# Transformer macaron layer: routed expert feed-forward around causal multi-head attention

A Trainium2 kernel in raw Bass, and a series of changes to it. Each change is traced through the code, then its result is given.

The kernel normalises and gates tokens, routes them to experts, and adds expert outputs through gathers and accumulating scatters, with a causal attention block that uses the same gate code. In `attention_block`, each batch loops over four groups of four heads; the sync engine stacks high and low parts of queries and keys into three buffers of `sq` and `sk`, and the tensor engine first forms scores for the row maxima. The negated maxima then go into row `ROWS` of `sq`, opposite a row of ones in `sk`, so the second score matmul subtracts them before the scalar engine's exponential. In this block PSUM banks are handed round in rings of two or three slots, and hand-written semaphores order the engines, the set-up writes and the transfers.

## The inputs

The reference program's inputs, by name, type and shape:

~~~text
L0_attn_x: float32 [4, 1024, 256]
L0_attn_W1: float32 [256, 768]
L0_attn_b1: float32 [768]
L0_attn_Wp: float32 [256, 256]
L0_attn_bp: float32 [256]
L0_ffn_gate_w: float32 [256, 8]
L0_ffn_w1: float32 [8, 256, 1024]
L0_ffn_w2: float32 [8, 1024, 256]
~~~

## The kernel

This version passes the check below. Parts that the changes do not touch are left out, as marked.

~~~python
from contextlib import ExitStack
import concourse.bass as bass
from concourse import mybir
ALU = mybir.AluOpType
ACT = mybir.ActivationFunctionType
AX = mybir.AxisListType
F32 = mybir.dt.float32
F32R = mybir.dt.float32r
BF16 = mybir.dt.bfloat16
F16 = mybir.dt.float16
I32 = mybir.dt.int32
U32 = mybir.dt.uint32
P = 128
BANK = 512
LN_EPS = 1e-5
PROB_BITS = 30
ds = bass.ds
class Shapes:
    def __init__(self, x, gate_w, w1):
        self.B, self.T, self.C = x.shape
        self.E = gate_w.shape[1]
        self.H = w1.shape[2]
# ... lines 23 to 34 left out
    def __init__(self, sem, depth):
        self.sem, self.depth = sem, depth
    def start(self, eng):
        eng.sem_inc(self.sem, self.depth)
    def wait_free(self, eng, k):
        eng.wait_ge(self.sem, k + 1)
    def emptied(self, ins):
        ins.then_inc(self.sem, 1)
    def wait_emptied(self, eng, k):
        eng.wait_ge(self.sem, k + 1 + self.depth)
class Chain:
    def __init__(self, eng, sem, base=0):
        self.eng, self.sem, self.base, self.n = eng, sem, base, 0
    def did(self, ins):
        ins.then_inc(self.sem, 1)
        self.n += 1
    def settle(self):
        self.eng.wait_ge(self.sem, self.base + self.n)
    def pause(self):
        self.settle()
        self.eng.sem_inc(self.sem, 1)
        self.n += 1
class Moments:
    DVE_STEPS = 3
# ... lines 59 to 67 left out
class Gate(Moments):
    DVE_STEPS = Moments.DVE_STEPS + 4
    def __init__(self, s, sb, sem, turn, score, tag, xT=None):
        super().__init__(s, sb, sem, tag)
        self.turn, self.score = turn, score
        self.row = sb(f"row{tag}", [P, s.TT, s.ROW], F32)
        self.xT = xT if xT is not None else sb(f"xT{tag}", [P, s.KC, s.T], F32)[:]
        self.top = sb(f"top{tag}", [P, s.TT], F32)
        self.sub = sb(f"sub{tag}", [P, s.TT, s.E], F32)
        self.ex = sb(f"ex{tag}", [P, s.TT, s.E], F32)
        self.tot = sb(f"tot{tag}", [P, s.TT], F32)
        self.inv = sb(f"inv{tag}", [P, s.TT], F32)
# ... lines 80 to 98 left out
def gate_rstd(g, pool, b, power):
    pool.wait_ge(g.var_ready, b + 1)
    pool.tensor_tensor(g.rstd[:], g.ve[:], power[:], ALU.pow).then_inc(g.rstd_ready, 1)
# ... lines 102 to 134 left out
def gate_exp(g, act, b):
    act.wait_ge(g.sub_ready, b + 1)
    act.activation(g.ex[:], g.sub[:], ACT.Exp).then_inc(g.ex_ready, 1)
def gate_softmax_front(g, dve, chain, b):
    s = g.s
# ... lines 140 to 144 left out
def gate_softmax_back(g, dve, chain, b, prob):
    s = g.s
    dve.wait_ge(g.ex_ready, b + 1)
    chain.did(dve.tensor_reduce(g.tot[:], g.ex[:], AX.X, ALU.add))
    chain.settle()
    chain.did(dve.reciprocal(g.inv[:], g.tot[:]))
    chain.settle()
    chain.did(dve.tensor_tensor(g.row[:, :, s.C:s.ROW], g.ex[:],
                                g.inv[:].unsqueeze(2).to_broadcast([P, s.TT, s.E]), ALU.mult))
    chain.settle()
# ... lines 155 to 161 left out
def gate_start(g, eng):
    eng.sem_inc(g.table_out, 16)
    eng.sem_inc(g.score_ready, 1)
    g.turn_ring.start(eng)
def norm_block(nc, s, c, x, table, acc, prob):
    with ExitStack() as ctx:
        sb = lambda n, sh, d: ctx.enter_context(nc.sbuf_tensor(n, sh, d))
        sem = c.sem
        turn = ctx.enter_context(nc.psum_tensor("turn_n", [P, 2, BANK], F32))
        score = ctx.enter_context(nc.psum_tensor("score_n", [P, s.TT, s.E], F32))
# ... lines 172 to 177 left out
        def _(sp):
            gate_start(g, sp)
            sp.dma_start(xin[:], xv[0]).then_inc(x_loaded, 16)
            sp.dma_start(c.gate[:], c.gate_w.rearrange("(k p) e -> p k e", p=P)).then_inc(c.gate_in, 16)
            sp.dma_start(acc, x.rearrange("b t c -> (b t) c")).then_inc(acc_init, 16)
            with sp.Fori(0, s.B - 1) as b:
                sp.wait_ge(g.row_ready, b + 1)
                sp.dma_start(xin[:], xv[b + 1]).then_inc(x_loaded, 16)
                gate_table(g, sp, b, table)
            gate_table(g, sp, s.B - 1, table)
            sp.wait_ge(acc_init, 16)
            sp.wait_ge(g.table_out, 16 * (s.B + 1))
        @block.gpsimd
        def _(pool):
            make_constants(nc, c, s, pool)
            with pool.Fori(0, s.B) as b:
                gate_rstd(g, pool, b, c.power)
        @block.tensor
        def _(pe):
            pe.wait_ge(c.made, c.MADE)
            pe.wait_ge(c.gate_in, 16)
            with pe.Fori(0, s.B) as b:
                gate_turn(g, pe, b, c.ident)
                gate_score(g, pe, b, c.gate)
        @block.scalar
        def _(act):
            with act.Fori(0, s.B) as b:
                gate_copy(g, act, b)
                gate_exp(g, act, b)
        @block.vector
        def _(dve):
            dve.wait_ge(c.made, c.MADE)
            convert_constants(nc, c, dve)
            with dve.Fori(0, s.B) as b:
                chain = Chain(dve, g.dve, b * g.DVE_STEPS)
                dve.wait_ge(x_loaded, 16 * (b + 1))
                gate_stats(g, dve, chain, xin)
                gate_rows(g, dve, b, xin)
                gate_softmax_front(g, dve, chain, b)
                gate_softmax_back(g, dve, chain, b, prob)
                assert chain.n == g.DVE_STEPS
class Constants:
    def __init__(self, nc, ctx, s, gate_w):
        sb = lambda n, sh, d: ctx.enter_context(nc.sbuf_tensor(n, sh, d))
        self.sem = lambda n: ctx.enter_context(nc.semaphore(n))
# ... lines 223 to 244 left out
    MADE = 10
# ... lines 246 to 273 left out
def route_block(nc, s, c, prob, index, tag):
    B, E, TT, BE = s.B, s.E, s.TT, s.BE
    with ExitStack() as ctx:
        sb = lambda n, sh, d: ctx.enter_context(nc.sbuf_tensor(n + tag, sh, d))
        ps = lambda n, sh: ctx.enter_context(nc.psum_tensor(n + tag, sh, F32))
# ... lines 279 to 296 left out
        def spread(v):
            return v.rearrange("p (b e) -> p b e", b=B).unsqueeze(2).to_broadcast([P, B, TT, E])
# ... lines 299 to 302 left out
        def running(pe, mask):
            for t in range(TT):
                for before in range(t):
                    pe.matmul(run[:, t, :], c.ones[:], mask[:, :, before, :], start=(before == 0), stop=False)
                last = pe.matmul(run[:, t, :], c.upto[:], mask[:, :, t, :], start=(t == 0), stop=True)
            return last
        block = ctx.enter_context(nc.Block())
# ... lines 310 to 359 left out
        def _(pe):
            hot_ring.start(pe)
            with pe.Fori(0, PROB_BITS) as k:
                pe.wait_ge(tried, k + 1)
                totals(pe, over).then_inc(counted, 1)
            pe.wait_ge(tried, PROB_BITS + 1)
            totals(pe, over)
            running(pe, equal).then_inc(counted, 1)
            pe.wait_ge(tried, PROB_BITS + 2)
            running(pe, fits).then_inc(counted, 1)
            with pe.Fori(0, E) as e:
                for b in range(B):
                    pe.wait_ge(hot_ready, e * B + b + 1)
                    for h in range(s.SH):
                        for t in range(TT):
                            last = pe.matmul(lists[:, ds(e * s.ST + b * s.SH + h, 1)],
                                             hot[:, b % 2, t, h * P:(h + 1) * P], c.tok[:, t:t + 1],
                                             start=(t == 0), stop=(t == TT - 1))
                    hot_ring.emptied(last)
def experts_block(nc, s, c, w1, w2, table, acc, index, tag):
    J, KC, Q, U, C, H = s.J, s.KC, s.Q, s.U, s.C, s.H
    W = Q * P
    WP = KC * H // J
    FIRST, LOOP = 2, 4
    LOOPS = (U - 2 * FIRST) // LOOP
    with ExitStack() as ctx:
        sb = lambda n, sh, d: ctx.enter_context(nc.sbuf_tensor(n + tag, sh, d))
        ps = lambda n, sh: ctx.enter_context(nc.psum_tensor(n + tag, sh, F32))
# ... lines 388 to 414 left out
        def dma_total(u, k):
            return 8 * Q * (u - k % 2) + 16 * Q
        def added_total(u, k):
            return dma_total(u, k) + 16 * Q
        def splits(u, k):
            return (J // 2) * (u - k % 2) + J
        def expert(u, k):
            return u // 2 if isinstance(u, int) else (u - k % 2) // 2
        def piece(weights_in, hi, lo, k, j):
            flat = lambda v: v.rearrange("p a b -> p (a b)")[:, j * WP:(j + 1) * WP]
            return flat(weights_in[:]), flat(hi[:, k]), flat(lo[:, k])
# ... lines 426 to 433 left out
        def hold(pool, sem, value):
            pool.wait_ge(sem, value)
            pool.sem_inc(pool_steps, 1)
        def known(u):
            return isinstance(u, int)
        def at_least(u, least):
            return u >= least if isinstance(u, int) else least <= FIRST
        def before(u, end):
            return u < end if isinstance(u, int) else True
        block = ctx.enter_context(nc.Block())
        @block.sync
        def _(sp):
            w1_v = w1.rearrange("e (k p) h -> e p k h", p=P)
            w2_v = w2.rearrange("e (j p) n -> e p j n", p=P)
            sp.dma_start(w1_in[:], w1_v[0]).then_inc(w1_loaded, 16)
            sp.dma_start(w2_in[:], w2_v[0]).then_inc(w2_loaded, 16)
            with sp.Fori(0, s.E - 1) as e:
                sp.wait_ge(w1_ready, J * (e + 1))
                sp.dma_start(w1_in[:], w1_v[e + 1]).then_inc(w1_loaded, 16)
                sp.wait_ge(w2_ready, J * (e + 1))
                sp.dma_start(w2_in[:], w2_v[e + 1]).then_inc(w2_loaded, 16)
        @block.gpsimd
        def _(pool):
            down_ring.start(pool)
            act_ring.start(pool)
            up_ring.start(pool)
            turn_ring.start(pool)
            def gather(u, k, reused=True):
                if at_least(u, 2):
                    pool.wait_ge(added[k % 2], added_total(u - 4, k))
                pool.tensor_copy(lists[:, k % 4, :], index[:, ds(u * Q, Q)]).then_inc(list_ready, 1)
                if reused:
                    pool.wait_ge(turned, KC * (u - 1))
                    pool.wait_ge(gained, u - 1)
                hold(pool, list_ready, u + 1)
                for q in range(Q):
                    pool.indirect_dma_start(rows[:, k % 2, q, :], None, table,
                                            bass.IndirectOffsetOnAxis(lists[:, k % 4, q:q + 1], 0)
                                            ).then_inc(gathered[k % 2], 16)
            def add(u, k):
                pool.wait_ge(added[k % 2], added_total(u - 2, k))
                for q in range(Q):
                    hold(pool, down_ring.sem, Q * u + q + 1 + down_ring.depth)
                    pool.indirect_dma_start(acc, bass.IndirectOffsetOnAxis(lists[:, k % 4, q:q + 1], 0),
                                            y[:, k % 2, q, :], None, compute_op=ALU.add
                                            ).then_inc(added[k % 2], 16)
            def body(u, k):
                if before(u, U - 2):
                    gather(u + 2, (k + 2) % LOOP)
                if at_least(u, 1):
                    add(u - 1, (k - 1) % LOOP)
            for k in range(2):
                pool.dma_start(y[:, k, 0, :], acc[0:P, :]).then_inc(added[k], 16 * Q)
                gather(k, k, reused=False)
            steps(pool, body)
            add(U - 1, (U - 1) % LOOP)
            for k in range(2):
                pool.wait_ge(added[k], added_total(U - 2 + k, k))
# ... lines 492 to 535 left out
        def _(act):
            def rows_hi(u, k, reused=True):
                if reused:
                    act.wait_ge(up_done, J * (u - 1))
                for kc in range(KC):
                    act.wait_ge(turned, KC * u + kc + 1)
                    act.activation(xT_hi[:, k % 2, kc, :], turn[:, kc, :], ACT.Copy).then_inc(xs_hi_ready, 1)
            def w1_piece(e, eb, j):
                act.wait_ge(w1_loaded, 16 * (e + 1))
                whole, hi, _ = piece(w1_in, w1_hi, w1_lo, eb, j)
                act.activation(hi, whole, ACT.Copy).then_inc(w1_hi_ready, 1)
            def w2_piece(e, eb, j):
                act.wait_ge(w2_loaded, 16 * (e + 1))
                whole, hi, _ = piece(w2_in, w2_hi, w2_lo, eb, j)
                act.activation(hi, whole, ACT.Copy).then_inc(w2_hi_ready, 1)
            def body(u, k):
                if before(u, U - 1):
                    rows_hi(u + 1, (k + 1) % LOOP, reused=at_least(u, 1))
                for j in range(J):
                    act.wait_ge(up_done, J * u + j + 1)
                    act_ring.wait_free(act, J * u + j)
                    up_ring.emptied(act.activation(act_f[:, j % 2, :], up[:, j % 4, :], ACT.Gelu))
                    if before(u, U - 2):
                        e = expert(u, k) + 1
                        if k % 2 == 0:
                            w1_piece(e, (k // 2 + 1) % 2, j)
                        else:
                            if j == 0 and at_least(u, 2):
                                act.wait_ge(down_done, Q * (u - 1))
                            w2_piece(e, (k // 2 + 1) % 2, j)
            for j in range(J):
                w1_piece(0, 0, j)
            for j in range(J):
                w2_piece(0, 0, j)
            rows_hi(0, 0, reused=False)
            steps(act, body)
        @block.vector
        def _(dve):
            def rows_lo(u, k, reused=True):
                for kc in range(KC):
                    dve.wait_ge(xs_hi_ready, KC * u + kc + 1)
# ... lines 577 to 598 left out
            def body(u, k):
                if before(u, U - 1):
                    rows_lo(u + 1, (k + 1) % LOOP, reused=not (known(u) and u < 3))
                for j in range(J):
                    if j == 0 and not (known(u) and u < 2):
                        dve.wait_ge(down_done, Q * (u - 1))
                    up_ring.wait_emptied(dve, J * u + j)
# ... lines 606 to 619 left out
            steps(dve, body)
            scale(U - 1, (U - 1) % LOOP)
class Slots:
    def __init__(self, ring, filled, order, b):
        assert len(order) % ring.depth == 0, len(order)
        self.ring, self.filled, self.order, self.base = ring, filled, order, b * len(order)
    def fill(self, pe, what):
        k = self.order.index(what)
        self.ring.wait_free(pe, self.base + k)
        return k % self.ring.depth
    def take(self, eng, what):
        k = self.order.index(what)
        eng.wait_ge(self.filled, self.base + k + 1)
        return k % self.ring.depth
    def wait_emptied(self, eng, what):
        self.ring.wait_emptied(eng, self.base + self.order.index(what))
def attention_block(nc, s, c, x1, W1, b1, Wp, bp, x2, table, prob):
    B, T, C, TT, KC = s.B, s.T, s.C, s.TT, s.KC
    NH, G, D = 16, 4, 16
    HG = NH // G
    PART = 3 * D
    ROWS = 4 * D
    STACKING = 16 * (2 * 4 * G + 1)
    VW = D + 1
    HALF = BANK
    HT = HALF // P
    SCALE = 1.0 / D ** 0.5
    NS = 3
    SETS = [(half, kt) for half in range(2) for kt in range(HT * (half + 1))]
    N = len(SETS)
    MAXES = [(h, qt, k0, min(k0 + BANK, (qt + 1) * P))
             for h in range(G) for qt in range(TT) for k0 in range(0, (qt + 1) * P, BANK)]
    PER_SET = 5
    def maxes(i):
        return MAXES[PER_SET * i:PER_SET * (i + 1)]
    def end_of(half):
        return HT - 1 if half == 0 else N - 1
    def steps():
        for hg in range(HG):
            for i in range(N):
                yield hg, i, ((hg - 1, 1) if i == 2 and hg else (hg, 0) if i == HT + 2 else None)
    TURNS = [(ch, half) for ch in range(KC) for half in range(2)]
    A_ORDER = [("x", n) for n in TURNS]
    for hg in range(HG):
        A_ORDER += [("qk", hg, half) for half in range(2)]
# ... lines 665 to 672 left out
        if out:
            A_ORDER += [("out", out)]
    A_ORDER += [("out", (HG - 1, 1))] + [("att", n) for n in TURNS] + [("proj", t) for t in range(TT)] + [("score",)]
    B_ORDER = [(hg, i, h) for hg in range(HG) for i in range(N) for h in range(G)]
    O_ORDER = [("out", (hg, half)) for hg in range(HG) for half in range(2)] + [("row", n) for n in TURNS]
    with ExitStack() as ctx:
        sb = lambda n, sh, d: ctx.enter_context(nc.sbuf_tensor(n + "_a", sh, d))
        ps = lambda n, sh: ctx.enter_context(nc.psum_tensor(n + "_a", sh, F32))
        sem = lambda n: c.sem(n + "_a")
        bankA, bankB, bankO = ps("bankA", [P, 3, BANK]), ps("bankB", [P, 3, BANK]), ps("bankO", [P, 2, BANK])
        gsb = lambda n, sh, d: ctx.enter_context(nc.sbuf_tensor(n, sh, d))
        m1 = Moments(s, gsb, c.sem, "_x1")
        xin = sb("xin", [P, TT, C], F32)
        att = sb("att", [P, TT, C], F32)
        xT_hi, xT_lo = sb("aT_hi", [P, KC, T], F32R), sb("aT_lo", [P, KC, T], F32R)
        wqk_hi, wqk_lo = (sb(n, [P, KC, HG, P], F32R) for n in ("wqk_hi", "wqk_lo"))
        wv_hi, wv_lo = (sb(n, [P, KC, NH, D], F32R) for n in ("wv_hi", "wv_lo"))
        wp_hi, wp_lo = (sb(n, [P, KC, C], F32R) for n in ("wp_hi", "wp_lo"))
        bqk = sb("bqk", [P, HG], F32)
        bv = sb("bv", [P, NH, D], F32)
        bo = sb("bo", [P, C], F32)
        qk_hi, qk_lo = (sb(n, [P, 2, T], F32R) for n in ("qk_hi", "qk_lo"))
        sq, sk = (sb(n, [P, NS, G, T], F32R) for n in ("sq", "sk"))
        val = sb("val", [P, TT, NH * VW + 16], F32)
        ex = sb("expo", [P, 2, G, BANK], F32)
        g = Gate(s, gsb, c.sem, None, None, "_a", xT=ex[:, 0].rearrange("p (k h) q -> p k (h q)", k=KC))
        oT = sb("oT", [P, T], F32)
        tops = sb("tops", [P, G, TT, 2], F32)
        ntop = sb("ntop", [P, G * TT], F32)
        ntopT = sb("ntopT", [G * TT, P], F32R)
        inv = sb("invs", [P, 2, HT, G], F32)
        A_filled, B_filled, O_filled = sem("A_filled"), sem("B_filled"), sem("O_filled")
        ringA, ringB, ringO = Ring(sem("A_free"), 3), Ring(sem("B_free"), 3), Ring(sem("O_free"), 2)
        w_loaded, w_hi_ready, w_ready, b_loaded, filled, padded = (
            sem(n) for n in ("w_loaded", "w_hi_ready", "w_ready", "b_loaded", "filled", "padded"))
        x_loaded, an_ready, hi_ready = (sem(n) for n in ("x_loaded", "an_ready", "hi_ready"))
        stacked, top_in = [sem(f"stacked{k}") for k in range(NS)], [sem(f"top_in{k}") for k in range(NS)]
        ntop_ready, masked, ex_used = (sem(n) for n in ("ntop_ready", "masked", "ex_used"))
        att_dve, att_ready, pool_steps, biased, x2_ready, x2_out = (
            sem(n) for n in ("att_dve", "att_ready", "pool_steps", "biased", "x2_ready", "x2_out"))
        HI_PER = 2 * len(TURNS) + 2 * HG
        DIAG = 2 * HT
        def slots(b):
            return (Slots(ringA, A_filled, A_ORDER, b), Slots(ringB, B_filled, B_ORDER, b),
                    Slots(ringO, O_filled, O_ORDER, b))
        def turns(hg, b):
            return b * len(range(hg % NS, HG, NS)) + hg // NS + 1
        def cols(i):
            half, kt = SETS[i]
            return max(kt - HT * half, 0) * P
        def crosses(i):
            half, kt = SETS[i]
            return kt + 1 if kt >= HT * half else 0
        flat = g.row[:].rearrange("p t r -> p (t r)")
        W1_in = flat[:, 0:KC * PART * NH].rearrange("p (k h r) -> p k h r", k=KC, r=PART)
        Wp_in = flat[:, KC * PART * NH:KC * (PART * NH + C)].rearrange("p (k n) -> p k n", k=KC)
        SPLITS = [(W1_in[:, k, :, 0:2 * D], *(w[:, k].rearrange("p a (g r) -> p (a g) r", g=G) for w in (wqk_hi, wqk_lo)))
                  for k in range(KC)]
        SPLITS += [(W1_in[:, k, :, 2 * D:PART], wv_hi[:, k], wv_lo[:, k]) for k in range(KC)]
        SPLITS += [(Wp_in[:, k], wp_hi[:, k], wp_lo[:, k]) for k in range(KC)]
        block = ctx.enter_context(nc.Block())
        @block.sync
        def _(sp):
            for r in (ringA, ringB, ringO):
                r.start(sp)
            sp.sem_inc(g.table_out, 16)
            sp.sem_inc(x2_out, 16)
            x1_v = x1.rearrange("(b t p) c -> b p t c", b=B, p=P)
            x2_v = x2.rearrange("(b t p) c -> b p t c", b=B, p=P)
            sp.dma_start(xin[:], x1_v[0]).then_inc(x_loaded, 16)
            sp.dma_start(W1_in.rearrange("p k h r -> p k (h r)"), W1.rearrange("(k p) n -> p k n", p=P)).then_inc(w_loaded, 16)
            sp.dma_start(Wp_in, Wp.rearrange("(k p) n -> p k n", p=P)).then_inc(w_loaded, 16)
            with nc.allow_non_contiguous_dma(reason="biases, a few hundred bytes each"):
                for h in range(NH):
                    sp.dma_start(bqk[32 * (h % G):32 * (h % G) + 2 * D, h // G:h // G + 1],
                                 b1[PART * h:PART * h + 2 * D].unsqueeze(1)).then_inc(b_loaded, 16)
                sp.dma_start(bv[:], b1.rearrange("(h r) -> h r", h=NH)[:, 2 * D:PART].unsqueeze(0).to_broadcast([P, NH, D])
                             ).then_inc(b_loaded, 16)
                sp.dma_start(bo[:], bp.unsqueeze(0).to_broadcast([P, C])).then_inc(b_loaded, 16)
            sp.wait_ge(filled, 2)
            sp.wait_ge(padded, 1)
            def stack(hg, b, A):
                k, q = hg % NS, hg % 2
                A.wait_emptied(sp, ("qk", hg, 1))
                if hg >= NS:
                    sp.wait_ge(ex_used, N * (HG * b + hg - NS + 1))
                sp.dma_start(sq[ROWS:ROWS + 1, k, :, :].bitcast(F32), sk[ROWS + 1:ROWS + 2, k, :, :].bitcast(F32)).then_inc(stacked[k], 16)
                for h in range(G):
                    lo, mid, up = 32 * h, 32 * h + D, 32 * h + 2 * D
                    for n, part in enumerate((qk_hi, qk_lo, qk_hi, qk_lo)):
                        sp.dma_start(sq[n * D:(n + 1) * D, k, h, :].bitcast(F32), part[lo:mid, q, :].bitcast(F32)).then_inc(stacked[k], 16)
                    for n, part in enumerate((qk_hi, qk_hi, qk_lo, qk_lo)):
                        sp.dma_start(sk[n * D:(n + 1) * D, k, h, :].bitcast(F32), part[mid:up, q, :].bitcast(F32)).then_inc(stacked[k], 16)
            def top_rows(hg, A):
                k = hg % NS
                A.wait_emptied(sp, ("top", hg))
                sp.dma_start(sq[ROWS:ROWS + 1, k, :, :].bitcast(F32).rearrange("p g (t q) -> p (g t) q", q=P),
                             ntopT[:].bitcast(F32)).then_inc(top_in[k], 16)
            with sp.Fori(0, B) as b:
                A, _, _ = slots(b)
                for hg in range(NS):
                    stack(hg, b, A)
                for hg in range(HG):
                    top_rows(hg, A)
                    if hg >= 1 and hg + NS - 1 < HG:
                        stack(hg + NS - 1, b, A)
                sp.wait_ge(x2_ready, TT * (b + 1))
                sp.dma_start(x2_v[b], att[:]).then_inc(x2_out, 16)
                sp.dma_start(xin[:], x1_v[(b + 1) % B]).then_inc(x_loaded, 16)
                gate_table(g, sp, b, table)
            sp.wait_ge(x2_out, 16 * (B + 1))
            sp.wait_ge(g.table_out, 16 * (B + 1))
            sp.wait_ge(x_loaded, 16 * (B + 1))
        @block.gpsimd
        def _(pool):
            pool.memset(sk[ROWS:P, :, :, :].bitcast(F32), 0.0).then_inc(filled, 1)
            pool.wait_ge(filled, 1)
            pool.memset(sk[ROWS:ROWS + 1, :, :, :].bitcast(F32), 1.0).then_inc(filled, 1)
            pool.wait_ge(filled, 2)
            pool.wait_ge(b_loaded, 16 * (NH + 2))
            with pool.Fori(0, B) as b:
                _, Bs, _ = slots(b)
                gate_rstd(m1, pool, b, c.power)
                pool.wait_ge(an_ready, b + 1)
                pool.tensor_tensor(xin[:], xin[:], bo[:].unsqueeze(1).to_broadcast([P, TT, C]), ALU.add).then_inc(biased, 1)
                for hg in range(HG):
                    for i in range(N):
                        if crosses(i):
                            Bs.wait_emptied(pool, (hg, i, G - 1))
                            pool.sem_inc(pool_steps, 1)
                            pool.affine_select(out=ex[:, i % 2, :, 0:P], in_=ex[:, i % 2, :, 0:P], compare_op=ALU.is_ge,
                                               fill=0.0, base=0, pattern=[[0, G], [1, P]],
                                               channel_multiplier=-1).then_inc(masked, 1)
                gate_rstd(g, pool, b, c.power)
        @block.tensor
        def _(pe):
            def split3(out, lhs, rhs, n, last):
                pe.matmul(out, lhs[0], rhs[0], start=(n == 0), stop=False)
                pe.matmul(out, lhs[0], rhs[1], start=False, stop=False)
                return pe.matmul(out, lhs[1], rhs[0], start=False, stop=last)
            def turn(slots, bank, src, name):
                for n in TURNS:
                    ch, half = n
                    k = slots.fill(pe, (name, n))
                    for t in range(HT):
                        last = pe.transpose(bank[:, k, t * P:(t + 1) * P],
                                            src[:, HT * half + t, ch * P:(ch + 1) * P], c.ident[:])
                    last.then_inc(slots.filled, 1)
            def project_qk(A, hg):
                for half in range(2):
                    k = A.fill(pe, ("qk", hg, half))
                    for ch in range(KC):
                        cut = slice(half * HALF, (half + 1) * HALF)
                        last = split3(bankA[:, k, :], (wqk_hi[:, ch, hg, :], wqk_lo[:, ch, hg, :]),
                                      (xT_hi[:, ch, cut], xT_lo[:, ch, cut]), ch, ch == KC - 1)
                    last.then_inc(A_filled, 1)
            def project_rows(A, name, w_hi, w_lo):
                for t in range(TT):
                    k = A.fill(pe, (name, t))
                    for ch in range(KC):
                        cut = slice(t * P, (t + 1) * P)
                        last = split3(bankA[:, k, 0:C], (xT_hi[:, ch, cut], xT_lo[:, ch, cut]),
                                      (w_hi[:, ch], w_lo[:, ch]), ch, ch == KC - 1)
                    last.then_inc(A_filled, 1)
            def scores_for_max(A, hg, m):
                h, qt, k0, k1 = m
                a = A.fill(pe, ("max", hg) + m)
                crossing = k1 == (qt + 1) * P
                last = pe.matmul(bankA[:, a, 0:k1 - k0], sq[:, hg % NS, h, qt * P:(qt + 1) * P],
                                 sk[:, hg % NS, h, k0:k1], start=True, stop=not crossing)
                if crossing:
                    last = pe.matmul(bankA[:, a, k1 - k0 - P:k1 - k0], c.identb[:], c.later[:], start=False, stop=True)
                last.then_inc(A_filled, 1)
            def turn_tops(A, b, hg):
                pe.wait_ge(ntop_ready, HG * b + hg + 1)
                a = A.fill(pe, ("top", hg))
                pe.transpose(bankA[0:G * TT, a, 0:P], ntop[:], c.ident[:]).then_inc(A_filled, 1)
            def scores(Bs, hg, i, h):
                half, kt = SETS[i]
                q0 = half * HALF + cols(i)
                k = Bs.fill(pe, (hg, i, h))
                pe.matmul(bankB[:, k, 0:HALF - cols(i)], sk[:, hg % NS, h, kt * P:(kt + 1) * P],
                          sq[:, hg % NS, h, q0:(half + 1) * HALF], start=True, stop=True).then_inc(B_filled, 1)
            def weigh(Bs, Os, b, hg, i):
                half, kt = SETS[i]
                Bs.wait_emptied(pe, (hg, i, G - 1))
                if crosses(i):
                    pe.wait_ge(masked, DIAG * (HG * b + hg) + crosses(i))
                out = ("out", (hg, half))
                k = Os.fill(pe, out) if kt == 0 else O_ORDER.index(out) % 2
                for h in range(G):
                    v0 = VW * (hg * G + h)
                    last = pe.matmul(bankO[32 * h:32 * (h + 1), k, cols(i):HALF], val[:, kt, v0:v0 + 32],
                                     ex[:, i % 2, h, 0:HALF - cols(i)], start=(kt == 0), stop=(i == end_of(half)))
                last.then_inc(ex_used, 1)
                if i == end_of(half):
                    pe.wait_ge(ex_used, N * (HG * b + hg) + i + 1)
                    pe.sem_inc(O_filled, 1)
            def turn_sums(A, Os, out):
                Os.wait_emptied(pe, ("out", out))
                a = A.fill(pe, ("out", out))
                for t in range(HT):
                    q0 = out[1] * HALF + t * P
                    last = pe.transpose(bankA[:, a, t * P:(t + 1) * P], oT[:, q0:q0 + P], c.ident[:])
                last.then_inc(A_filled, 1)
            pe.wait_ge(w_ready, len(SPLITS))
            pe.wait_ge(filled, 2)
            pe.wait_ge(padded, 3)
            with pe.Fori(0, B) as b:
                A, Bs, Os = slots(b)
                pe.wait_ge(an_ready, b + 1)
                turn(A, bankA, att, "x")
                A.wait_emptied(pe, ("x", TURNS[-1]))
                for hg in range(HG):
                    project_qk(A, hg)
                    if hg == 0:
                        project_rows(A, "v", wv_hi, wv_lo)
                pe.wait_ge(stacked[0], STACKING * turns(0, b))
                for m in MAXES:
                    scores_for_max(A, 0, m)
                turn_tops(A, b, 0)
                before = None
                for hg, i, out in steps():
                    more = maxes(i) if hg + 1 < HG else []
                    if i == 0:
                        pe.wait_ge(top_in[hg % NS], 16 * turns(hg, b))
                        if more:
                            pe.wait_ge(stacked[(hg + 1) % NS], STACKING * turns(hg + 1, b))
                    for h in range(G):
                        scores(Bs, hg, i, h)
# ... lines 903 to 913 left out
                pe.wait_ge(att_ready, b + 1)
                turn(A, bankA, att, "att")
                A.wait_emptied(pe, ("att", TURNS[-1]))
                project_rows(A, "proj", wp_hi, wp_lo)
                pe.wait_ge(g.row_ready, b + 1)
                turn(Os, bankO, g.row, "row")
                Os.wait_emptied(pe, ("row", TURNS[-1]))
                a = A.fill(pe, ("score",))
                for t in range(TT):
                    for ch in range(KC):
                        last = pe.matmul(bankA[:, a, t * s.E:(t + 1) * s.E], g.xT[:, ch, t * P:(t + 1) * P],
                                         c.gate[:, ch, :], start=(ch == 0), stop=(ch == KC - 1))
                last.then_inc(A_filled, 1)
        @block.scalar
        def _(act):
            def high(A, what, out, func=ACT.Copy, **bias):
                k = A.take(act, what)
                act.activation(out, bankA[:, k, :], func, **bias).then_inc(hi_ready, 1)
            act.wait_ge(w_loaded, 32)
            for whole, hi, _ in SPLITS:
                act.activation(hi, whole, ACT.Copy).then_inc(w_hi_ready, 1)
            act.wait_ge(b_loaded, 16 * (NH + 2))
            with act.Fori(0, B) as b:
                A, Bs, Os = slots(b)
                def copy_sums(out):
                    k = Os.take(act, ("out", out))
                    hg, half = out
                    if hg:
                        A.wait_emptied(act, ("out", (hg - 1, half)))
                    Os.ring.emptied(act.activation(oT[:, half * HALF:(half + 1) * HALF], bankO[:, k, :], ACT.Copy))
                for n in TURNS:
                    high(A, ("x", n), xT_hi[:, n[0], n[1] * HALF:(n[1] + 1) * HALF])
                for hg in range(HG):
                    if hg >= 2:
                        act.wait_ge(stacked[(hg - 2) % NS], STACKING * turns(hg - 2, b))
                    for half in range(2):
                        high(A, ("qk", hg, half), qk_hi[:, hg % 2, half * HALF:(half + 1) * HALF], ACT.Identity,
                             bias=bqk[:, hg:hg + 1])
                for hg, i, _ in steps():
                    n = hg * N + i
                    for h in range(G):
                        k = Bs.take(act, (hg, i, h))
                        if h == 0:
                            if n >= 2:
                                act.wait_ge(ex_used, N * HG * b + n - 1)
                        Bs.ring.emptied(act.activation(ex[:, i % 2, h, 0:HALF - cols(i)], bankB[:, k, 0:HALF - cols(i)],
                                                       ACT.Exp, scale=SCALE))
                    if i == HT:
                        copy_sums((hg, 0))
                    if i == 0 and hg:
                        copy_sums((hg - 1, 1))
                copy_sums((HG - 1, 1))
                for n in TURNS:
                    high(A, ("att", n), xT_hi[:, n[0], n[1] * HALF:(n[1] + 1) * HALF])
                for n in TURNS:
                    k = Os.take(act, ("row", n))
                    Os.ring.emptied(act.activation(g.xT[:, n[0], n[1] * HALF:(n[1] + 1) * HALF], bankO[:, k, :], ACT.Copy))
                A.wait_emptied(act, ("score",))
                act.activation(g.ex[:], g.sub[:], ACT.Exp).then_inc(g.ex_ready, 1)
        @block.vector
        def _(dve):
            for n, (whole, hi, lo) in enumerate(SPLITS):
                dve.wait_ge(w_hi_ready, n + 1)
                dve.tensor_tensor(lo, whole, hi.bitcast(F32), ALU.subtract).then_inc(w_ready, 1)
            dve.memset(sq[ROWS:P, :, :, :].bitcast(F32), 0.0).then_inc(padded, 1)
            dve.memset(tops[:], -3e38).then_inc(padded, 1)
            dve.memset(val[:], 1.0).then_inc(padded, 1)
            dve.wait_ge(padded, 3)
            dve.wait_ge(w_ready, len(SPLITS))
            with dve.Fori(0, B) as b:
                A, _, _ = slots(b)
                norm = Chain(dve, m1.dve, Moments.DVE_STEPS * b)
                gate = Chain(dve, g.dve, Gate.DVE_STEPS * b)
                HEAD_STEPS = 2 * HG
                heads = Chain(dve, att_dve, HEAD_STEPS * b)
                def rest(nth, what, out, hi, bias=None):
                    k = A.take(dve, what)
                    dve.wait_ge(hi_ready, HI_PER * b + nth + 1)
                    ringA.emptied(dve.tensor_tensor(out, bankA[:, k, :], hi.bitcast(F32), ALU.subtract) if bias is None else
                                  dve.scalar_tensor_tensor(out, bankA[:, k, :], bias, hi.bitcast(F32), ALU.add, ALU.subtract))
                def rest_turned(first, name):
                    for n, (ch, half) in enumerate(TURNS):
                        cut = slice(half * HALF, (half + 1) * HALF)
                        rest(first + n, (name, (ch, half)), xT_lo[:, ch, cut], xT_hi[:, ch, cut])
                def largest(hg, m):
                    h, qt, k0, k1 = m
                    k = A.take(dve, ("max", hg) + m)
                    ringA.emptied(dve.tensor_reduce(tops[:, h, qt, k0 // BANK:k0 // BANK + 1], bankA[:, k, 0:k1 - k0],
                                                    AX.X, ALU.max))
                def negate_tops(hg):
                    A.wait_emptied(dve, ("max", hg) + MAXES[-1])
                    dve.tensor_reduce(ntop[:].rearrange("p (g t) -> p g t", g=G), tops[:], AX.X, ALU.max,
                                      negate=True).then_inc(ntop_ready, 1)
                def copy_tops(hg):
                    k = A.take(dve, ("top", hg))
                    if hg >= 1:
                        dve.wait_ge(top_in[(hg - 1) % NS], 16 * turns(hg - 1, b))
                    ins = dve.tensor_copy(ntopT[:], bankA[0:G * TT, k, 0:P])
                    ringA.emptied(ins)
                def divide(out):
                    hg, half = out
                    k = A.take(dve, ("out", out))
                    sums = bankA[:, k, :].rearrange("p (t g d) -> p t g d", t=HT, g=G)
                    heads.did(dve.reciprocal(inv[:, half].unsqueeze(3), sums[:, :, :, D:D + 1]))
                    heads.settle()
# ... lines 1019 to 1031 left out
                for hg in range(HG):
# ... lines 1033 to 1036 left out
                    if hg == 0:
                        for t in range(TT):
                            k = A.take(dve, ("v", t))
                            ringA.emptied(dve.tensor_tensor(
                                val[:, t, 0:NH * VW].rearrange("p (h w) -> p h w", w=VW)[:, :, 0:D],
                                bankA[:, k, 0:C].rearrange("p (h d) -> p h d", d=D), bv[:], ALU.add))
                for m in MAXES:
                    largest(0, m)
# ... lines 1045 to 1061 left out
                for t in range(TT):
                    k = A.take(dve, ("proj", t))
                    ins = dve.tensor_tensor(att[:, t, :], bankA[:, k, 0:C], xin[:, t, :], ALU.add)
                    ringA.emptied(ins)
                A.wait_emptied(dve, ("proj", TT - 1))
# ... lines 1067 to 1069 left out
                k = A.take(dve, ("score",))
                score = bankA[:, k, 0:TT * s.E].rearrange("p (t e) -> p t e", e=s.E)
                gate.did(dve.tensor_reduce(g.top[:], score, AX.X, ALU.max))
                gate.settle()
# ... lines 1074 to 1077 left out
def macaron_layer(nc, x, W1, b1, Wp, bp, gate_w, w1, w2, out):
    s = Shapes(x, gate_w, w1)
    with ExitStack() as ctx:
        c = Constants(nc, ctx, s, gate_w)
        prob = ctx.enter_context(nc.sbuf_tensor("prob", [P, s.BE * s.TT], F32))
        index = ctx.enter_context(nc.sbuf_tensor("index", [P, s.E * s.ST], U32))
        table = nc.dram_tensor("table", (s.B * s.T, s.ROW), F32).ap()
        x1 = nc.dram_tensor("x1", (s.B * s.T, s.C), F32).ap()
# ... lines 1086 to 1092 left out
_INS = ["L0_attn_x", "L0_attn_W1", "L0_attn_b1", "L0_attn_Wp", "L0_attn_bp", "L0_ffn_gate_w", "L0_ffn_w1", "L0_ffn_w2"]
_OUTS = [((4, 1024, 256), "float32")]
def kernel(**inputs):
# ... lines 1096 to 1101 left out
    for name in _INS:
        a = _np.ascontiguousarray(inputs[name])
        arrays[f"in_{name}_dram"] = a
        args.append(nc.dram_tensor(f"in_{name}_dram", a.shape, _mybir.dt.from_np(a.dtype), kind="ExternalInput").ap())
    for i, (shape, dtype) in enumerate(_OUTS):
        dt = _mybir.dt.from_np(_np.dtype(dtype))
        args.append(nc.dram_tensor(f"out_{i}_dram", shape, dt, kind="ExternalOutput").ap())
# ... lines 1109 to 1113 left out
~~~

## The check

Each version is built for the chip and then run in the instruction-level simulator with its race detector on. The run must end, and the outputs must be finite and agree with the reference within bounds. A version can fail by a data race (a PSUM bank conflict among them), a semaphore race, a deadlock, NaN or inf, wrong values, a read of memory that it has not written, or a refusal by the build. The simulator fills memory that was never written with NaN and refuses most reads of bytes that still belong to an earlier tile.

## Change 1, to the kernel above

~~~diff
--- before.py
+++ after.py
@@ -639,7 +639,7 @@
     HG = NH // G
     PART = 3 * D
     ROWS = 4 * D
-    STACKING = 16 * (2 * 4 * G + 1)
+    STACKING = 2 * 4 * G * 16
     VW = D + 1
     HALF = BANK
     HT = HALF // P
@@ -692,7 +692,7 @@
         bv = sb("bv", [P, NH, D], F32)
         bo = sb("bo", [P, C], F32)
         qk_hi, qk_lo = (sb(n, [P, 2, T], F32R) for n in ("qk_hi", "qk_lo"))
-        sq, sk = (sb(n, [P, NS, G, T], F32R) for n in ("sq", "sk"))
+        sq, sk = (sb(n, [ROWS + 1, NS, G, T], F32R) for n in ("sq", "sk"))
         val = sb("val", [P, TT, NH * VW + 16], F32)
         ex = sb("expo", [P, 2, G, BANK], F32)
         g = Gate(s, gsb, c.sem, None, None, "_a", xT=ex[:, 0].rearrange("p (k h) q -> p k (h q)", k=KC))
@@ -703,8 +703,8 @@
         inv = sb("invs", [P, 2, HT, G], F32)
         A_filled, B_filled, O_filled = sem("A_filled"), sem("B_filled"), sem("O_filled")
         ringA, ringB, ringO = Ring(sem("A_free"), 3), Ring(sem("B_free"), 3), Ring(sem("O_free"), 2)
-        w_loaded, w_hi_ready, w_ready, b_loaded, filled, padded = (
-            sem(n) for n in ("w_loaded", "w_hi_ready", "w_ready", "b_loaded", "filled", "padded"))
+        w_loaded, w_hi_ready, w_ready, b_loaded, ones_in, filled, padded = (
+            sem(n) for n in ("w_loaded", "w_hi_ready", "w_ready", "b_loaded", "ones_in", "filled", "padded"))
         x_loaded, an_ready, hi_ready = (sem(n) for n in ("x_loaded", "an_ready", "hi_ready"))
         stacked, top_in = [sem(f"stacked{k}") for k in range(NS)], [sem(f"top_in{k}") for k in range(NS)]
         ntop_ready, masked, ex_used = (sem(n) for n in ("ntop_ready", "masked", "ex_used"))
@@ -749,14 +749,14 @@
                 sp.dma_start(bv[:], b1.rearrange("(h r) -> h r", h=NH)[:, 2 * D:PART].unsqueeze(0).to_broadcast([P, NH, D])
                              ).then_inc(b_loaded, 16)
                 sp.dma_start(bo[:], bp.unsqueeze(0).to_broadcast([P, C])).then_inc(b_loaded, 16)
-            sp.wait_ge(filled, 2)
-            sp.wait_ge(padded, 1)
+            sp.wait_ge(filled, 1)
+            for k in range(NS):
+                sp.dma_start(sk[ROWS:ROWS + 1, k, :, :].bitcast(F32), ex[0:1].rearrange("p a (m g) q -> p (a m) (g q)", g=2)).then_inc(ones_in, 16)
             def stack(hg, b, A):
                 k, q = hg % NS, hg % 2
                 A.wait_emptied(sp, ("qk", hg, 1))
                 if hg >= NS:
                     sp.wait_ge(ex_used, N * (HG * b + hg - NS + 1))
-                sp.dma_start(sq[ROWS:ROWS + 1, k, :, :].bitcast(F32), sk[ROWS + 1:ROWS + 2, k, :, :].bitcast(F32)).then_inc(stacked[k], 16)
                 for h in range(G):
                     lo, mid, up = 32 * h, 32 * h + D, 32 * h + 2 * D
                     for n, part in enumerate((qk_hi, qk_lo, qk_hi, qk_lo)):
@@ -785,10 +785,9 @@
             sp.wait_ge(x_loaded, 16 * (B + 1))
         @block.gpsimd
         def _(pool):
-            pool.memset(sk[ROWS:P, :, :, :].bitcast(F32), 0.0).then_inc(filled, 1)
-            pool.wait_ge(filled, 1)
-            pool.memset(sk[ROWS:ROWS + 1, :, :, :].bitcast(F32), 1.0).then_inc(filled, 1)
-            pool.wait_ge(filled, 2)
+            pool.memset(ex[0:1], 1.0).then_inc(filled, 1)
+            pool.memset(tops[:], -3e38).then_inc(filled, 1)
+            pool.memset(val[:], 1.0).then_inc(filled, 1)
             pool.wait_ge(b_loaded, 16 * (NH + 2))
             with pool.Fori(0, B) as b:
                 _, Bs, _ = slots(b)
@@ -838,8 +837,8 @@
                 h, qt, k0, k1 = m
                 a = A.fill(pe, ("max", hg) + m)
                 crossing = k1 == (qt + 1) * P
-                last = pe.matmul(bankA[:, a, 0:k1 - k0], sq[:, hg % NS, h, qt * P:(qt + 1) * P],
-                                 sk[:, hg % NS, h, k0:k1], start=True, stop=not crossing)
+                last = pe.matmul(bankA[:, a, 0:k1 - k0], sq[0:ROWS, hg % NS, h, qt * P:(qt + 1) * P],
+                                 sk[0:ROWS, hg % NS, h, k0:k1], start=True, stop=not crossing)
                 if crossing:
                     last = pe.matmul(bankA[:, a, k1 - k0 - P:k1 - k0], c.identb[:], c.later[:], start=False, stop=True)
                 last.then_inc(A_filled, 1)
@@ -876,8 +875,7 @@
                     last = pe.transpose(bankA[:, a, t * P:(t + 1) * P], oT[:, q0:q0 + P], c.ident[:])
                 last.then_inc(A_filled, 1)
             pe.wait_ge(w_ready, len(SPLITS))
-            pe.wait_ge(filled, 2)
-            pe.wait_ge(padded, 3)
+            pe.wait_ge(ones_in, 16 * NS)
             with pe.Fori(0, B) as b:
                 A, Bs, Os = slots(b)
                 pe.wait_ge(an_ready, b + 1)
@@ -933,6 +931,7 @@
             for whole, hi, _ in SPLITS:
                 act.activation(hi, whole, ACT.Copy).then_inc(w_hi_ready, 1)
             act.wait_ge(b_loaded, 16 * (NH + 2))
+            act.wait_ge(ones_in, 16 * NS)
             with act.Fori(0, B) as b:
                 A, Bs, Os = slots(b)
                 def copy_sums(out):
@@ -975,10 +974,7 @@
             for n, (whole, hi, lo) in enumerate(SPLITS):
                 dve.wait_ge(w_hi_ready, n + 1)
                 dve.tensor_tensor(lo, whole, hi.bitcast(F32), ALU.subtract).then_inc(w_ready, 1)
-            dve.memset(sq[ROWS:P, :, :, :].bitcast(F32), 0.0).then_inc(padded, 1)
-            dve.memset(tops[:], -3e38).then_inc(padded, 1)
-            dve.memset(val[:], 1.0).then_inc(padded, 1)
-            dve.wait_ge(padded, 3)
+            dve.wait_ge(filled, 3)
             dve.wait_ge(w_ready, len(SPLITS))
             with dve.Fori(0, B) as b:
                 A, _, _ = slots(b)
~~~

This change cuts `sq` and `sk` to `ROWS + 1` partitions, fills row `ROWS` of `sk` by DMA from `ex`, moves the `tops` and `val` memsets to gpsimd, and lowers `STACKING`. Two things are to be checked: whether `filled` and `ones_in` order every set-up write before its first reader or overwriter, and whether row `ROWS` of `sq` holds the right values whenever a matmul reads it.

`pool.memset(ex[0:1], 1.0)` and the memsets of `tops` and `val` each add 1 to `filled`, and all start at partition 0. The Trainium skill's "GPSIMD Engine Reference" says a Q7 core starts an instruction after its share of the previous one, and completion needs all eight cores' writes landed. So `filled` at 1 means `ex[0:1]` is written before the three copies read it. They add 48 to `ones_in`, which PE awaits before reading `sk` and ACT before overwriting `ex`. `dve.wait_ge(filled, 3)` covers `tops` and `val`; PE reads `val` only after DVE's `ntop_ready`. Every set-up write is ordered.

`scores_for_max` now reads `0:ROWS`, so row 64 of `sq` has one writer, `top_rows`, and one reader, `scores`, behind `top_in`. Buffer 0 is rewritten for `hg` 3 only after `stack` has waited for the 12 `ex_used` counts of `hg` 0. Across batches, `top_rows` waits on slots PE fills after the old scores. `stack` keeps 32 transfers, 512 increments, equal to `STACKING`. The row is right at each read.

Verdict: it passes the check.

Result: the version passed the check.

## Change 2, on top of change 1

This one passes the check and is taken as given; a later change starts from it.

~~~diff
--- before.py
+++ after.py
@@ -703,8 +703,8 @@
         inv = sb("invs", [P, 2, HT, G], F32)
         A_filled, B_filled, O_filled = sem("A_filled"), sem("B_filled"), sem("O_filled")
         ringA, ringB, ringO = Ring(sem("A_free"), 3), Ring(sem("B_free"), 3), Ring(sem("O_free"), 2)
-        w_loaded, w_hi_ready, w_ready, b_loaded, ones_in, filled, padded = (
-            sem(n) for n in ("w_loaded", "w_hi_ready", "w_ready", "b_loaded", "ones_in", "filled", "padded"))
+        w_loaded, w_hi_ready, w_ready, b_loaded, ones_in, filled = (
+            sem(n) for n in ("w_loaded", "w_hi_ready", "w_ready", "b_loaded", "ones_in", "filled"))
         x_loaded, an_ready, hi_ready = (sem(n) for n in ("x_loaded", "an_ready", "hi_ready"))
         stacked, top_in = [sem(f"stacked{k}") for k in range(NS)], [sem(f"top_in{k}") for k in range(NS)]
         ntop_ready, masked, ex_used = (sem(n) for n in ("ntop_ready", "masked", "ex_used"))
~~~

## Change 3, on top of change 2

~~~diff
--- before.py
+++ after.py
@@ -639,7 +639,7 @@
     HG = NH // G
     PART = 3 * D
     ROWS = 4 * D
-    STACKING = 2 * 4 * G * 16
+    STACKING = 16 * (2 * 4 * G + 1)
     VW = D + 1
     HALF = BANK
     HT = HALF // P
~~~

This change raises the constant `STACKING` from 32 transfers' worth of increments to 33. Two things are to be checked: whether the transfers that `stack` issues bring `stacked[k]` to `STACKING * turns(hg, b)` at each wait, and whether the scalar engine's wait on `stacked` still covers all reads of `qk_hi` before its overwrite.

In the version it starts from, `stack` runs `for h in range(G)` with four transfers into `sq` and four into `sk` per head. That is 32 transfers of 16, so `stack(0, b, A)` brings `stacked[0]` to 512. `STACKING` is now 16 * 33 = 528, and `turns(0, 0)` is 1, so a wait for the first turn asks for 528. One turn falls 16 short.

In batch 0 the scalar engine, at `hg` 2, waits for `stacked[0]` to reach 528 before overwriting `qk_hi`. A full 512 would already cover every read, but in this batch only `stack` for `hg` 3 can add more. The sync engine reaches that after `stack` for `hg` 2, whose `A.wait_emptied(sp, ("qk", hg, 1))` needs the vector engine to empty that slot. The vector engine's `rest` needs a ninth `hi_ready`: four `"x"` tiles and two each for `hg` 0 and 1 gave eight. The ninth stands behind the scalar engine's wait, so the circle closes. The tensor engine's own wait on `stacked[0]` has the same shortfall, but follows every `project_qk`.

Verdict: it deadlocks.

Result: the version deadlocked.

~~~text
DeadlockException: Deadlock detected!
simulate(): machine quiescent with 18 timeline(s) still parked — deadlock:
  Core 0: DVE waits for ACT, ACT waits for SP, SP waits for DVE.
  The program has branches, so an instruction said to be still to come may never run.
  Core 0: DVE is stuck at I-8390 (TensorScalarPtr, kernel.py:989): hi_ready_a (Sem172) is 8 and must be >= 9. ACT I-7175 (Activation, kernel.py:929) adds 1 on each pass of its loop, and ACT is stuck in that loop at I-7212; 15 more instructions would add to it.
  Core 0: ACT is stuck at I-7212 (RegisterAlu, just before kernel.py:929): stacked0_a (Sem173) is 512 and must be >= 528. SP I-4243 (DMACopy, kernel.
~~~

## Change 4, to the kernel above

~~~diff
--- before.py
+++ after.py
@@ -838,8 +838,8 @@
                 h, qt, k0, k1 = m
                 a = A.fill(pe, ("max", hg) + m)
                 crossing = k1 == (qt + 1) * P
-                last = pe.matmul(bankA[:, a, 0:k1 - k0], sq[:, hg % NS, h, qt * P:(qt + 1) * P],
-                                 sk[:, hg % NS, h, k0:k1], start=True, stop=not crossing)
+                last = pe.matmul(bankA[:, a, 0:k1 - k0], sq[0:ROWS, hg % NS, h, qt * P:(qt + 1) * P],
+                                 sk[0:ROWS, hg % NS, h, k0:k1], start=True, stop=not crossing)
                 if crossing:
                     last = pe.matmul(bankA[:, a, k1 - k0 - P:k1 - k0], c.identb[:], c.later[:], start=False, stop=True)
                 last.then_inc(A_filled, 1)
~~~

This change limits both operands of the first matmul in `scores_for_max` to partitions `0:ROWS`. Two things are to be checked: whether the dropped partitions of `sq` and `sk` contribute nothing to the scores that `largest` reduces, and whether the transfers that `stack` and `top_rows` make into row `ROWS` of `sq` stay ordered with each other and with `scores`.

gpsimd clears `sk[ROWS:P]` and then sets row 64 to 1.0; the vector engine clears `sq[ROWS:P]`. The first transfer of each `stack` copies zeros from row 65 of `sk` over row 64 of `sq`. During the maximum pass the dropped products are therefore 0 times 1 in row 64 and 0 times 0 in rows 65 to 127. The sums in `bankA` that `largest` reduces are unchanged, and the masking matmul still accumulates onto the same columns.

`stack` still issues 33 transfers, matching `STACKING` at 528. The Trainium skill's "DMA: Bandwidth & Descriptors" gives no order between two transfers except a wait on the full count. PE waits for that count before the maxima, and `top_rows` waits until `("top", hg)` is emptied, after those maxima, so the zeros have landed before the tops overwrite them. `scores` waits on `top_in`. `stack` for `hg` 3 waits for the 12 `ex_used` counts of `hg` 0. In the next batch it waits on `"qk"` slots whose matmuls follow the old scores. Row 64 stays ordered.

Verdict: it passes the check.

Result: the version passed the check.
